# A change to a kernel

A Trainium2 kernel in Tile. Each change is traced through the code before it is run; then its result is given, and at the end why.

## The inputs

From the reference program:

~~~python
kernel_name = 'mk_gnn_resnorm_d1_gnn_r8_dc64ba'
_drawn_inputs = setup_inputs
def setup_inputs(seed: int=0):
    np.random.seed(seed)
    _w = jnp.asarray
    def _rec_inputs():
        import jax
        import jax.numpy as jnp
        _gk = jax.random.key(seed)
        x = -0.001812 + 1 * jax.random.normal(jax.random.fold_in(_gk, 1), (12500, 32), jnp.float32)
        _s = jax.random.randint(jax.random.fold_in(_gk, 2), (200000,), 0, 12500, jnp.int32)
        _d = jax.random.randint(jax.random.fold_in(_gk, 3), (200000,), 0, 12500, jnp.int32)
        _loop = jnp.arange(12500, dtype=jnp.int32)
        src = jnp.concatenate([_s, _d, _loop])
        dst = jnp.concatenate([_d, _s, _loop])
        _o = jnp.argsort(dst, stable=True)
        src = src[_o]
        dst = dst[_o]
        edge_attr_10 = jax.random.uniform(jax.random.fold_in(_gk, 12), (412500, 10), jnp.float32, 0.0, 0.999998)
        edge_attr_3 = 0.00158508 + 0.999651 * jax.random.normal(jax.random.fold_in(_gk, 13), (412500, 3), jnp.float32)
        edge_weight = jax.random.uniform(jax.random.fold_in(_gk, 14), (412500,), jnp.float32, 0.0, 0.999997)
        return (x, src, dst, edge_attr_10, edge_attr_3, edge_weight)
    x, src, dst, edge_attr_10, edge_attr_3, edge_weight = _rec_inputs()
    def _L0_gnn_setup():
        import jax, jax.numpy as jnp
        import numpy as np
        SQRT3 = 3.0 ** 0.5
        def _mlp(emb, w1, w2):
            h = jax.nn.relu(emb @ w1 / jnp.sqrt(jnp.float32(w1.shape[0])))
            return h @ w2 / jnp.sqrt(jnp.float32(w2.shape[0]))
        key = jax.random.key(seed)
        ks = jax.random.split(key, 10)
        N, E = (1250, 20000)
        x = jax.random.normal(ks[0], (N, 32), jnp.float32)
        edge_src = jax.random.randint(ks[1], (E,), 0, N)
        edge_dst = jax.random.randint(ks[2], (E,), 0, N)
        edge_vec = jax.random.normal(ks[3], (E, 3), jnp.float32)
        emb = jax.random.uniform(ks[4], (E, 10), jnp.float32)
        norm = jax.random.uniform(ks[5], (E,), jnp.float32)
        fc1_w1 = jax.random.normal(ks[6], (10, 16), jnp.float32)
        fc1_w2 = jax.random.normal(ks[7], (16, 512), jnp.float32)
        fc2_w1 = jax.random.normal(ks[8], (10, 16), jnp.float32)
        fc2_w2 = jax.random.normal(ks[9], (16, 384), jnp.float32)
        return dict(x=x, edge_src=edge_src, edge_dst=edge_dst, edge_vec=edge_vec, emb=emb, norm=norm, num_nodes=N, fc1_w1=fc1_w1, fc1_w2=fc1_w2, fc2_w1=fc2_w1, fc2_w2=fc2_w2)
    _L0_gnn_all = _L0_gnn_setup()
    _L0_gnn_in = {k: v for k, v in _L0_gnn_all.items() if k in ('fc1_w1', 'fc1_w2', 'fc2_w1', 'fc2_w2')}
    del _L0_gnn_all
    return {'x': x, 'src': src, 'dst': dst, 'edge_attr_10': edge_attr_10, 'edge_attr_3': edge_attr_3, 'edge_weight': edge_weight, 'L0_gnn_fc1_w1': _L0_gnn_in['fc1_w1'], 'L0_gnn_fc1_w2': _L0_gnn_in['fc1_w2'], 'L0_gnn_fc2_w1': _L0_gnn_in['fc2_w1'], 'L0_gnn_fc2_w2': _L0_gnn_in['fc2_w2']}
def setup_inputs(seed=0):
    import zlib
    import numpy as np
    out = dict(_drawn_inputs(seed))
    spreads = {}
    factors = {}
    for name, (base, spread) in spreads.items():
        noise = np.random.default_rng([zlib.crc32(name.encode()), seed]).standard_normal(out[name].shape)
        drawn = base * np.exp(spread * noise) if base else spread * noise
        out[name] = jnp.asarray(drawn.astype(out[name].dtype))
    for name, factor in factors.items():
        out[name] = (out[name] * factor).astype(out[name].dtype)
    return out
~~~

## The kernel

This version passes the check below.

~~~python
from contextlib import ExitStack
from types import SimpleNamespace
import concourse.bass as bass
import concourse.tile as tile
from concourse import mybir
from concourse.masks import make_identity
from concourse._compat import with_exitstack
F32 = mybir.dt.float32
BF16 = mybir.dt.bfloat16
I32 = mybir.dt.int32
AF = mybir.ActivationFunctionType
OP = mybir.AluOpType
AX = mybir.AxisListType
PSUM = bass.MemoryType.PSUM
DRAM = bass.MemoryType.DRAM
P = 128
NJ = 4
NT = 4
BE = P * NT
GE = NJ * BE
C = NJ * NT
WIN = P // NJ
CH = 8
SQRT3 = 3.0**0.5
EPS = 1e-5
@with_exitstack
def gnn(ctx, tc, a, acc):
    nc = tc.nc
    N, D = a["x"].shape
    NG = a["src"].shape[1] // C
    H = 16
    nt, nv, ns, ng, sy = nc.tensor, nc.vector, nc.scalar, nc.gpsimd, nc.sync
    const = ctx.enter_context(tc.tile_pool(name="const", bufs=1))
    dram = ctx.enter_context(tc.tile_pool(name="dram", bufs=1, space=DRAM))
    ident = const.tile([P, P], F32, name="ident")
    make_identity(nc, ident)
    negI = const.tile([P, P], BF16, name="negI")
    nv.tensor_scalar_mul(negI, ident, -1.0)
    r1 = const.tile([P, 4, 4, 8], F32, name="r1")
    nv.memset(r1, 0.0)
    for k in range(4):
        nv.tensor_reduce(r1[:, k, k, :], ident.rearrange("p (h w) -> p w h", w=8), AX.X, OP.add)
    jk = const.tile([P, NJ, 4], F32, name="jk")
    nv.tensor_reduce(jk, ident.rearrange("p (j k u) -> p j k u", j=NJ, k=4), AX.X, OP.add)
    jm = const.tile([P, NJ], F32, name="jm")
    nv.tensor_reduce(jm, jk, AX.X, OP.add)
    r2 = const.tile([P, 2, 2, 2, NJ, 4], F32, name="r2")
    nv.memset(r2, 0.0)
    for w in range(2):
        nv.tensor_add(r2[:, 0, w, w, :, 0], jk[:, :, 0], jk[:, :, 1])
        nv.tensor_copy(r2[:, 0, w, w, :, 1], jk[:, :, 2])
        nv.tensor_copy(r2[:, 0, w, w, :, 2], jk[:, :, 3])
        nv.tensor_add(r2[:, 1, w, w, :, 0], jk[:, :, 0], jk[:, :, 1])
        nv.tensor_add(r2[:, 1, w, w, :, 1], jk[:, :, 2], jk[:, :, 3])
    perm = const.tile([P, NJ, 2, 2, 8], F32, name="perm")
    for q in range(2):
        nv.tensor_copy(perm[:, :, q], ident.rearrange("p (j q k u) -> p j q k u", j=NJ, q=2, k=2)[:, :, 0])
    iota_i = const.tile([P, P], I32, name="iota_i")
    ng.iota(iota_i, pattern=[[1, P]], base=0, channel_multiplier=0)
    iota = const.tile([P, P], F32, name="iota")
    nv.tensor_copy(iota, iota_i)
    lane_i = const.tile([P, 1], I32, name="lane_i")
    ng.iota(lane_i, pattern=[[0, 1]], base=0, channel_multiplier=1)
    lane = const.tile([P, 1], F32, name="lane")
    nv.tensor_copy(lane, lane_i)
    nlane = const.tile([P, 1], F32, name="nlane")
    nv.tensor_copy(nlane, lane)
    for j in range(1, NJ):
        nv.scalar_tensor_tensor(nlane, jm[:, j:j + 1], -float(WIN * j), nlane, op0=OP.mult, op1=OP.add)
    lower = const.tile([P, P], F32, name="lower")
    ng.memset(lower, 1.0)
    ng.affine_select(lower, lower, pattern=[[-1, P]], compare_op=OP.is_ge, fill=0.0, base=0, channel_multiplier=1)
    spare = const.tile([P, 1], F32, name="spare")
    nv.tensor_scalar(spare, lane, float(N), None, op0=OP.add)
    w1bd = const.tile([NJ * 10, 2, H, NJ], F32, name="w1bd")
    wt = const.tile([96, 4, P], BF16, name="wt")
    wl = const.tile([P, 8, 2, 4, 8], BF16, name="wl")
    idx_g = const.tile([P, NG], I32, name="idx_g")
    idx_s = const.tile([P, NG], I32, name="idx_s")
    nw0 = const.tile([P, NG], F32, name="nw0")
    nwoff = const.tile([P, NG], F32, name="nwoff")
    d0 = const.tile([P, NG, NJ], F32, name="d0")
    stray = const.tile([1, 1], I32, name="stray")
    sy.dma_start(acc[0:N, :], a["x"])
    with tc.tile_pool(name="pre", bufs=1) as pre:
        zero = pre.tile([P, D], F32, name="zero")
        nv.memset(zero, 0.0)
        sy.dma_start(acc[N:N + P, :], zero)
        nv.memset(w1bd, 0.0)
        w1t = pre.tile([NJ * 10, 2, H], F32, name="w1t")
        for j in range(NJ):
            for l, w in enumerate((a["fc1_w1"], a["fc2_w1"])):
                sy.dma_start(w1t[j * 10:(j + 1) * 10, l, :], w)
        nv.tensor_scalar_mul(w1t, w1t, 1.0 / 10.0**0.5)
        jten = pre.tile([NJ * 10, NJ], F32, name="jten")
        nv.tensor_reduce(jten, ident[:NJ * 10, :NJ * 10].rearrange("p (j e) -> p j e", e=10), AX.X, OP.add)
        for j in range(NJ):
            nv.tensor_mul(w1bd[:, :, :, j], w1t, jten[:, j:j + 1, None].to_broadcast([NJ * 10, 2, H]))
        def parts(dst, w, shape, tag):
            d = pre.tile(shape, F32, name=f"d{tag}")
            nv.tensor_copy(dst[:, 0], w)
            nv.tensor_sub(d, w, dst[:, 0])
            nv.tensor_copy(dst[:, 1], d)
            nv.tensor_sub(d, d, dst[:, 1])
            nv.tensor_copy(dst[:, 2], d)
        a1 = 1.0 / 32.0**0.5
        wa = pre.tile([16, 4, H, 8], F32, name="wa")
        for ty in range(4):
            sy.dma_start(wa[:, ty], a["fc1_w2"][:, ty * 128:(ty + 1) * 128].rearrange("h (u w) -> u h w", w=8))
        nv.tensor_scalar_mul(wa, wa, 0.25 * a1)
        nv.tensor_scalar_mul(wa[:, 2], wa[:, 2], SQRT3)
        wap = pre.tile([16, 3, 4, P], BF16, name="wap")
        parts(wap, wa.rearrange("u t h w -> u t (h w)"), [16, 4, P], "a")
        was = dram.tile([4, 16, 3, P], BF16, name="was")
        for ty in range(4):
            sy.dma_start(was[ty], wap[:, :, ty, :])
        for ty in range(4):
            b = 0
            for n in (3, 2, 1):
                sy.dma_start(wt[b:b + 16 * n, ty, :], was[ty, :, 0:n, :])
                b += 16 * n
        wb = pre.tile([H, 6, 8, 8], F32, name="wb")
        sy.dma_start(wb.rearrange("h t u w -> h (t u w)"), a["fc2_w2"])
        nv.tensor_scalar_mul(wb, wb, 0.25 * 0.25)
        nv.tensor_scalar_mul(wb[:, 4], wb[:, 4], SQRT3)
        wr = pre.tile([H, 8, 2, 4, 8], F32, name="wr")
        for q, kinds in enumerate(((0, 1, 5, 5), (2, 3, 4, 5))):
            for k, ty in enumerate(kinds):
                nv.tensor_copy(wr[:, :, q, k, :], wb[:, ty].rearrange("h u w -> h w u"))
        wbp = pre.tile([H, 3, 512], BF16, name="wbp")
        parts(wbp, wr.rearrange("h w q k u -> h (w q k u)"), [H, 512], "b")
        wbs = dram.tile([H, 3, 512], BF16, name="wbs")
        sy.dma_start(wbs, wbp)
        b = 0
        wlf = wl.rearrange("p w q k u -> p (w q k u)")
        for n in (3, 3, 2):
            sy.dma_start(wlf[b:b + 16 * n, :], wbs[:, 0:n, :])
            b += 16 * n
        w0 = pre.tile([P, NG], F32, name="w0")
        woff = pre.tile([P, NG], F32, name="woff")
        drow = pre.tile([P, NG, NT, NJ], I32, name="drow")
        sy.dma_start(drow.rearrange("p g t j -> p (g t j)"), a["dst"][0:1, :].to_broadcast([P, NG * C]))
        nv.tensor_copy(d0, drow[:, :, 0, :])
        nv.tensor_scalar_mul(w0, d0[:, :, 0], jm[:, 0:1])
        for j in range(1, NJ):
            nv.scalar_tensor_tensor(w0, d0[:, :, j], jm[:, j:j + 1], w0, op0=OP.mult, op1=OP.add)
        nv.tensor_scalar(w0, w0, nlane, None, op0=OP.add)
        nv.tensor_sub(woff, w0, d0[:, :, 0])
        nv.tensor_scalar_mul(nw0, w0, -1.0)
        nv.tensor_scalar_mul(nwoff, woff, -1.0)
        nv.tensor_scalar(idx_g, w0, float(N - 1), None, op0=OP.min)
        nv.tensor_scalar(idx_s, d0[:, :, 0], lane, None, op0=OP.add)
        dall = pre.tile([P, NG, NT, NJ], I32, name="dall")
        sy.dma_start(dall.rearrange("p g t j -> p (g t j)"), a["dst"])
        dlf = pre.tile([P, NG, NT, NJ], F32, name="dlf")
        nv.tensor_copy(dlf, dall)
        nv.tensor_sub(dlf, dlf, d0[:, :, None, :].to_broadcast([P, NG, NT, NJ]))
        lim = pre.tile([P, 4], F32, name="lim")
        nv.tensor_reduce(lim[:, 0:1], dlf.rearrange("p g t j -> p (g t j)"), AX.X, OP.max)
        nv.tensor_reduce(lim[:, 1:2], woff, AX.X, OP.max)
        nv.tensor_reduce(lim[:, 2:3], dlf.rearrange("p g t j -> p (g t j)"), AX.X, OP.min)
        nv.tensor_reduce(lim[:, 3:4], woff, AX.X, OP.min)
        nv.tensor_scalar(lim[:, 0:1], lim[:, 0:1], WIN - 0.5, None, op0=OP.is_gt)
        nv.tensor_scalar(lim[:, 1:2], lim[:, 1:2], P - 0.5, None, op0=OP.is_gt)
        nv.tensor_scalar(lim[:, 2:4], lim[:, 2:4], -0.5, None, op0=OP.is_lt)
        one = pre.tile([P, 1], F32, name="one")
        nv.memset(one, 1.0)
        with tc.tile_pool(name="pre_ps", bufs=1, space=PSUM) as pps:
            pl = pps.tile([1, 4], F32, name="pl")
            nt.matmul(pl, one, lim, start=True, stop=True)
            out_of = pre.tile([1, 1], F32, name="out_of")
            nv.tensor_reduce(out_of, pl, AX.X, OP.add)
            nv.tensor_copy(stray, out_of)
    def stages(w, ps, dr):
        def chunk(q, n, g0):
            c = n * C
            tb = w.tile([P, CH, 7 * C], F32, name="tb", bufs=2)
            si = w.tile([P, CH * C], I32, name="si", bufs=2)
            v = w.tile([P, 3, CH * C], F32, name="v", bufs=1)
            sq = w.tile([P, 3, CH * C], F32, name="sq", bufs=1)
            n2 = w.tile([P, CH * C], F32, name="n2", bufs=1)
            y = w.tile([P, CH * C], F32, name="y", bufs=1)
            z = w.tile([P, CH * C], F32, name="z", bufs=1)
            q["tb"], q["si"] = tb, si
            n2, y, z = n2[:, :c], y[:, :c], z[:, :c]
            r = tb[:, :n, 0:48].rearrange("p g (k c) -> p k g c", k=3)
            rz = tb[:, :n, 32:48]
            sg = tb[:, :n, 80:96]
            def by_group(x):
                return x.rearrange("p (g c) -> p g c", c=C)
            sy.dma_start(v[:, :, :c], a["vec"][:, :, bass.ds(g0 * C, c)])
            sy.dma_start(tb[:, :n, 96:112], by_group(a["weight"][:, bass.ds(g0 * C, c)]))
            sy.dma_start(si[:, :c], a["src"][:, bass.ds(g0 * C, c)])
            yield
            ns.activation(sq[:, :, :c], v[:, :, :c], AF.Square)
            yield
            ng.tensor_add(n2, sq[:, 0, :c], sq[:, 1, :c])
            yield
            ng.tensor_add(n2, n2, sq[:, 2, :c])
            yield
            ns.activation(z, n2, AF.Sqrt)
            yield
            nv.reciprocal(y, z)
            yield
            ng.tensor_mul(z, n2, y)
            yield
            ng.tensor_mul(z, z, y)
            yield
            nv.tensor_scalar(z, z, -0.5, 1.5, op0=OP.mult, op1=OP.add)
            yield
            ng.tensor_mul(y, y, z)
            yield
            ng.tensor_mul(r, v[:, :, :c].rearrange("p k (g c) -> p k g c", c=C),
                          by_group(y)[:, None].to_broadcast([P, 3, n, C]))
            yield
            nv.tensor_scalar(sg, rz, 0.0, 2.0, op0=OP.is_ge, op1=OP.mult)
            nv.tensor_scalar(sg, sg, -1.0, None, op0=OP.add)
            yield
            ng.tensor_mul(by_group(z), sg, rz)
            yield
            nv.tensor_scalar(z, z, 1.0, None, op0=OP.add)
            nv.reciprocal(y, z)
            yield
            ng.tensor_mul(tb[:, :n, 48:80].rearrange("p g (k c) -> p k g c", k=2), r[:, 0:2],
                          by_group(y)[:, None].to_broadcast([P, 2, n, C]))
        def views(t):
            tb = t["q"]["tb"][:, t["i"], :]
            t["r"] = tb[:, 0:48].rearrange("p (k c) -> p k c", k=3)
            t["p"] = tb[:, 48:80].rearrange("p (k c) -> p k c", k=2)
            t["s"] = tb[:, 80:96]
            t["n"] = tb[:, 96:112]
        def start(t):
            g = t["g"]
            t["xg"] = w.tile([P, C, 2, D], F32, name="xg", bufs=2)
            xw = t["xw"] = w.tile([P, D], F32, name="xw", bufs=3)
            ng.indirect_dma_start(out=xw, out_offset=None, in_=a["x"],
                                  in_offset=bass.IndirectOffsetOnAxis(ap=idx_g[:, g:g + 1], axis=0))
        def gather(t, c):
            i = t["i"] * C + c
            ng.indirect_dma_start(out=t["xg"][:, c, 0, :], out_offset=None, in_=a["x"],
                                  in_offset=bass.IndirectOffsetOnAxis(ap=t["q"]["si"][:, i:i + 1], axis=0))
        def load(t):
            g = t["g"]
            em = t["em"] = w.tile([NJ * 10, BE], F32, name="em", bufs=2)
            sy.dma_start(em, a["emb"][g])
            dt = t["dt"] = w.tile([P, BE], I32, name="dt", bufs=2)
            for j in range(NJ):
                sy.dma_start(dt[j * WIN:(j + 1) * WIN, :], a["dst_t"][g, j:j + 1, :].to_broadcast([WIN, BE]))
        def is_zero(x, y, bias):
            ns.activation(x, y, AF.Abs, bias=bias)
            ns.activation(x, x, AF.Relu, bias=1.0, scale=-1.0)
        def onehot(t):
            g = t["g"]
            oh = t["oh"] = w.tile([P, BE], F32, name="oh", bufs=1)
            is_zero(oh, t["dt"], nw0[:, g:g + 1])
            bd = t["bd"] = w.tile([P, NJ, D], F32, name="bd", bufs=1)
            ng.tensor_mul(bd, t["xw"][:, None, :].to_broadcast([P, NJ, D]), jm[:, :, None].to_broadcast([P, NJ, D]))
        def dest(t):
            px = ps.tile([P, NT, NJ * D], F32, name="px", tag="misc", bufs=2)
            for k in range(NT):
                nt.matmul(px[:, k, :], t["oh"][:, k * P:(k + 1) * P], t["bd"].rearrange("p j d -> p (j d)"), start=True, stop=True)
            ns.activation(t["xg"][:, :, 1, :], px.rearrange("p t (j d) -> p (t j) d", j=NJ), AF.Copy)
        def places(t):
            po = ps.tile([P, NT, P], F32, name="pt", tag="misc", bufs=2)
            for k in range(NT):
                nt.matmul(po[:, k, :], t["oh"][:, k * P:(k + 1) * P], ident, is_transpose=True, start=(k == 0), stop=True,
                          skip_group_check=True)
            oe = t["oe"] = w.tile([P, C, WIN], F32, name="oe", bufs=6)
            ns.activation(oe.rearrange("p c n -> p (c n)"), po.rearrange("p t q -> p (t q)"), AF.Copy)
        def rotate(t, n):
            xg = t["xg"]
            xt = xg.rearrange("p (t j) s d -> p t j s d", t=NT)
            if n == 0:
                t["fe"] = w.tile([P, NT, 4, 2, 8, NJ], F32, name="fe", bufs=2)
                t["m"] = w.tile([P, 3, C * 2, 8], F32, name="m", bufs=1)
            fe, m = t["fe"], t["m"]
            def kind(k):
                return fe[:, :, k].rearrange("p t s u j -> p t j s u")
            al = kind(1).rearrange("p t j s u -> p t j (s u)")
            dd = m[:, 0]
            ddt = dd.rearrange("p (t j s) u -> p t j (s u)", t=NT, s=2)
            ddc = dd.rearrange("p (c s) u -> p c (s u)", s=2)
            pd = m[:, 1:3].rearrange("p k (c s) u -> p k c (s u)", s=2)
            if n == 0:
                ns.activation(kind(0), xt[:, :, :, :, 0:8], AF.Copy)
                for s in range(2):
                    nv.tensor_mul(m.rearrange("p k (c s) u -> p k c s u", s=2)[:, :, :, s],
                                  xg[:, :, s, 8:32].rearrange("p c (k u) -> p k c u", k=3),
                                  t["r"][:, :, :, None].to_broadcast([P, 3, C, 8]))
            elif n == 1:
                nv.tensor_add(m[:, 0], m[:, 0], m[:, 1])
            elif n == 2:
                nv.tensor_add(al, ddt, m[:, 2].rearrange("p (t j s) u -> p t j (s u)", t=NT, s=2))
            elif n == 3:
                nv.tensor_mul(dd.rearrange("p (c s) u -> p c s u", s=2), xg[:, :, :, 24:32],
                              t["s"][:, :, None, None].to_broadcast([P, C, 2, 8]))
            elif n == 4:
                nv.tensor_add(ddt, ddt, al)
            elif n == 5:
                nv.tensor_mul(pd, ddc[:, None].to_broadcast([P, 2, C, 16]), t["p"][:, :, :, None].to_broadcast([P, 2, C, 16]))
            else:
                k = n - 6
                nv.tensor_sub(kind(2 + k), xt[:, :, :, :, 8 + 8 * k:16 + 8 * k],
                              m[:, 1 + k].rearrange("p (t j s) u -> p t j s u", t=NT, s=2))
        def split(pt, f3, lo, k, func=AF.Copy, scale=1.0):
            if k:
                nt.matmul(pt[lo:, :], negI[lo:, lo:], f3[lo:, k - 1, :], start=False, stop=True, skip_group_check=True)
            if func == AF.Copy:
                ns.activation(f3[lo:, k, :], pt[lo:, :], AF.Copy)
            else:
                ns.activation(f3[lo:, k, :], pt[lo:, :], func, scale=scale if k < 2 else 1.0)
        def feat(t, kp, k):
            fe = t["fe"]
            if k == 0:
                t["pf"] = pf = ps.tile([P, BE], F32, name="pf", tag="misc", bufs=2)
                for i in range(NT):
                    src = fe[:, i, 2 * kp:2 * kp + 2].rearrange("p k s u j -> p (k s u j)")
                    nt.matmul(pf[:, i * P:(i + 1) * P], src, ident, is_transpose=True, start=(i == 0), stop=True, skip_group_check=True)
                t["f3"] = w.tile([P, 3, BE], BF16, name="f3", bufs=2)
            split(t["pf"], t["f3"], 0, k)
            if k == 2:
                sc = t["sc", kp] = dr.tile([3, P, BE], BF16, name=f"sc{kp}")
                sy.dma_start(sc.rearrange("a l n -> l a n"), t["f3"])
        def stack(t, kd):
            sc = t["sc", kd // 2]
            k = kd % 2
            st = t["st", kd] = w.tile([96, NJ, BE], BF16, name=f"st{kd}", bufs=2)
            b = 0
            for part, rep in enumerate((3, 2, 1)):
                src = sc[part, k * 64:(k + 1) * 64, :].rearrange("(i j) n -> i (j n)", j=NJ)
                sy.dma_start(st[b:b + 16 * rep].rearrange("p j n -> p (j n)"), src[:, None, :].to_broadcast([16, rep, NJ * BE]))
                b += 16 * rep
        def hidden(t, k):
            if k == 0:
                ph = t["ph"] = ps.tile([P, BE], F32, name="ph", tag="misc", bufs=2)
                nt.matmul(ph, w1bd.rearrange("p l h j -> p (l h j)"), t["em"], start=True, stop=True)
                t["h3"] = w.tile([P, 3, BE], BF16, name="h3", bufs=1)
            split(t["ph"], t["h3"], 64, k, AF.Relu, 1.0 - 2.0**-8)
            if k == 0:
                h1 = w.tile([64, BE], F32, name="h1", bufs=1)
                ns.activation(h1, t["ph"][0:64, :], AF.Relu)
                s1 = t["s1"] = dr.tile([64, BE], F32, name="s1")
                sy.dma_start(s1, h1)
            if k == 2:
                s2 = t["s2"] = dr.tile([3, 64, BE], BF16, name="s2")
                sy.dma_start(s2.rearrange("a l n -> l a n"), t["h3"][64:128])
        def stack_h(t):
            hr = t["hr"] = w.tile([P, NJ, BE], F32, name="hr", bufs=2)
            sy.dma_start(hr.rearrange("p j n -> p (j n)"),
                         t["s1"].rearrange("(i j) n -> i (j n)", j=NJ)[:, None, :].to_broadcast([16, 8, NJ * BE]))
            h2 = t["h2"] = w.tile([P, NJ, BE], BF16, name="h2", bufs=3)
            b = 0
            for part, rep in enumerate((3, 3, 2)):
                src = t["s2"][part].rearrange("(i j) n -> i (j n)", j=NJ)
                sy.dma_start(h2[b:b + 16 * rep].rearrange("p j n -> p (j n)"), src[:, None, :].to_broadcast([16, rep, NJ * BE]))
                b += 16 * rep
        def first_fill(t, s):
            kp, j = divmod(s, NJ)
            pw = ps.tile([P, 2, BE], F32, name="pw", tag="pw", bufs=2)
            st = [t["st", k] for k in (2 * kp, 2 * kp + 1)]
            if kp == 0:
                for q in range(2):
                    nt.matmul(pw[:, q], wt[:, 2 * q], st[0][:, j], start=True, stop=False)
                    nt.matmul(pw[:, q], wt[:, 2 * q + 1], st[1][:, j], start=False, stop=True)
            else:
                for q in range(2):
                    nt.matmul(pw[:, q], wt[:, 3], st[q][:, j], start=True, stop=True)
            t["pw1", s] = pw
        def first_mul(t, s):
            pw = t.pop(("pw1", s))
            kp, j = divmod(s, NJ)
            pr = w.tile([P, 2, BE], F32, name="p1", bufs=5)
            nv.tensor_mul(pr, pw, t["hr"][:, None, j].to_broadcast([P, 2, BE]))
            t.setdefault("p1", {})[kp, j] = pr
        def first_sum(t, k):
            if k == 0:
                t["pb"] = ps.tile([P, BE], F32, name="pb", bufs=1)
            pb = t["pb"]
            for j in range(NJ):
                nt.matmul(pb[32 * j:32 * j + 32, :], r1[:, k].rearrange("p a b -> p (a b)"), t["p1"][k // 2, j][:, k % 2],
                          start=(k == 0), stop=(k == 3))
        def between(t, k):
            if k == 0:
                g12 = t["g12"] = w.tile([P, 2, BE], F32, name="g12", bufs=2)
                ns.activation(g12[:, 0], t["pb"], AF.Copy)
            else:
                g12 = t["g12"]
                pq = ps.tile([P, BE], F32, name="pq", tag="pb", bufs=1)
                nt.matmul(pq, perm.rearrange("p a b c d -> p (a b c d)"), g12[:, 0], start=True, stop=True)
                ns.activation(g12[:, 1], pq, AF.Copy)
        WS = ((0, 2), (4, 6), (1, 3), (5, 7))
        def second_fill(t, s):
            q, m = divmod(s, 4)
            pw = ps.tile([P, 2, BE], F32, name="pw", tag="pw", bufs=2)
            for i, wi in enumerate(WS[m]):
                for j in range(NJ):
                    nt.matmul(pw[32 * j:32 * j + 32, i], wl[:, wi, q].rearrange("p k u -> p (k u)"), t["h2"][:, j], start=True, stop=True)
            t["pw2", s] = pw
        def second_mul(t, s):
            pw = t.pop(("pw2", s))
            q, m = divmod(s, 4)
            pr = w.tile([P, 2, BE], F32, name="p2", bufs=4)
            nv.tensor_mul(pr, pw, t["g12"][:, None, q].to_broadcast([P, 2, BE]))
            t.setdefault("p2", {})[q, m] = pr
        def second_sum(t, q, v):
            if v == 0:
                t["po", q] = ps.tile([P, BE], F32, name="po", bufs=1)
            po = t["po", q]
            for m in (2 * v, 2 * v + 1):
                for i, wi in enumerate(WS[m]):
                    c = wi // 2
                    nt.matmul(po[32 * c:32 * c + 32, :], r2[:, q, v].rearrange("p a b c -> p (a b c)"), t["p2"][q, m][:, i],
                              start=(v == 0), stop=(v == 1))
            if v == 1:
                if q == 0:
                    t["o"] = w.tile([P, 2, BE], F32, name="o", bufs=2)
                ns.activation(t["o"][:, q], po, AF.Copy)
        def out_t(t, q):
            pe = ps.tile([P, NT, 8, NJ, 4], F32, name="pe", tag="misc", bufs=2)
            for k in range(NT):
                nt.matmul(pe[:, k].rearrange("p w j o -> p (w j o)"), t["o"][:, q, k * P:(k + 1) * P], ident, is_transpose=True,
                          start=(k == 0), stop=True, skip_group_check=True)
            if q == 0:
                t["ms"] = w.tile([P, 5, C, 8], F32, name="ms", bufs=2)
                t["ce"] = w.tile([P, 3, C, 8], F32, name="ce", bufs=1)
                t["th"] = w.tile([P, 2, C, 8], F32, name="th", bufs=1)
            def ev(dst, o, f):
                ns.activation(dst.rearrange("p (t j) w -> p t j w", t=NT), pe[:, :, :, :, o].rearrange("p t w j -> p t j w"), f)
            if q == 0:
                ev(t["th"][:, 1], 0, AF.Tanh)
                ev(t["ce"][:, 0], 1, AF.Copy)
                ev(t["ce"][:, 1], 2, AF.Copy)
            else:
                ev(t["th"][:, 0], 0, AF.Tanh)
                ev(t["ce"][:, 2], 1, AF.Copy)
        def back(t, n):
            ce, ms = t["ce"], t["ms"]
            if n == 0:
                t["tw"] = w.tile([P, 3, C, 8], F32, name="tw", bufs=1)
                t["td"] = w.tile([P, 2, C, 8], F32, name="td", bufs=1)
            tw, td = t["tw"], t["td"]
            r, sg = t["r"], t["s"]
            if n == 0:
                nv.tensor_mul(tw[:, 0:2], ce[:, 0:2], t["p"][:, :, :, None].to_broadcast([P, 2, C, 8]))
            elif n == 1:
                nv.tensor_add(td[:, 0], tw[:, 0], tw[:, 1])
            elif n == 2:
                nv.tensor_sub(td[:, 1], td[:, 0], ce[:, 2])
            elif n == 3:
                nv.tensor_mul(tw, td[:, 1, None].to_broadcast([P, 3, C, 8]), r[:, :, :, None].to_broadcast([P, 3, C, 8]))
            elif n == 4:
                nv.tensor_sub(ms[:, 2:4], ce[:, 0:2], tw[:, 0:2])
            elif n == 5:
                nv.tensor_mul(td[:, 0], td[:, 0], sg[:, :, None].to_broadcast([P, C, 8]))
            elif n == 6:
                nv.scalar_tensor_tensor(ms[:, 4], td[:, 0], -1.0, tw[:, 2], op0=OP.mult, op1=OP.subtract)
            elif n == 7:
                nv.tensor_mul(ms[:, 0:2], t["th"], t["n"][:, None, :, None].to_broadcast([P, 2, C, 8]))
            else:
                nv.tensor_mul(ms[:, 2:5], ms[:, 2:5], ms[:, 0, None].to_broadcast([P, 3, C, 8]))
        def shift(t):
            sh = t["sh"] = w.tile([P, P], F32, name="sh", bufs=1)
            is_zero(sh, iota, nwoff[:, t["g"]:t["g"] + 1])
        def add(t, k):
            g = t["g"]
            if k == 0:
                pm = t["pm"] = ps.tile([P, 2, D], F32, name="pm", tag="misc", bufs=2)
                for i in range(NT):
                    for j in range(NJ):
                        nt.matmul(pm[32 * j:32 * j + 32, 0, :], t["oe"][:, i * NJ + j, :], t["ms"][:, 1:5, i * NJ + j, :],
                                  start=(i == 0), stop=(i == NT - 1))
                sm = t["sm"] = w.tile([P, D], F32, name="sm", bufs=2)
                ns.activation(sm, pm[:, 0, :], AF.Copy)
            elif k == 1:
                pm = t["pm"]
                nt.matmul(pm[:, 1, :], t["sh"], t["sm"], start=True, stop=True)
                tot = t["tot"] = w.tile([P, D], F32, name="tot", bufs=2)
                ns.activation(tot, pm[:, 1, :], AF.Copy)
            else:
                ng.indirect_dma_start(out=acc, out_offset=bass.IndirectOffsetOnAxis(ap=idx_s[:, g:g + 1], axis=0),
                                      in_=t["tot"], in_offset=None, compute_op=OP.add)
        def load_any(i):
            q = {}
            for _ in chunk(q, 1, i):
                pass
            t = {"g": i, "i": 0, "q": q}
            views(t)
            di = w.tile([P, C], I32, name="di")
            sy.dma_start(di, a["dst"][:, bass.ds(i * C, C)])
            em = t["em"] = w.tile([NJ * 10, BE], F32, name="em", bufs=2)
            sy.dma_start(em, a["emb"][bass.ds(i, 1)].rearrange("o e n -> (o e) n"))
            xg = t["xg"] = w.tile([P, C, 2, D], F32, name="xg", bufs=2)
            for c in range(C):
                for s, idx in enumerate((q["si"], di)):
                    ng.indirect_dma_start(out=xg[:, c, s, :], out_offset=None, in_=a["x"],
                                          in_offset=bass.IndirectOffsetOnAxis(ap=idx[:, c:c + 1], axis=0))
            t["df"] = w.tile([P, C], F32, name="df")
            nv.tensor_copy(t["df"], di)
            return t
        def add_any(t):
            df = t["df"]
            for c in range(C):
                pr = ps.tile([P, P], F32, name="pr", tag="misc")
                nt.transpose(pr, df[:, c:c + 1].to_broadcast([P, P]), ident)
                sel = w.tile([P, P], F32, name="sel")
                cnt = w.tile([P, 1], F32, name="cnt")
                nv.scalar_tensor_tensor(sel, pr, df[:, c:c + 1], lower, op0=OP.is_equal, op1=OP.mult, accum_out=cnt)
                pm = ps.tile([P, D], F32, name="pa", tag="misc")
                nt.matmul(pm, sel, t["ms"][:, 1:5, c, :], start=True, stop=True)
                tot = w.tile([P, D], F32, name="tota")
                ns.activation(tot, pm, AF.Copy)
                off = w.tile([P, 1], F32, name="off")
                nv.tensor_sub(off, spare, df[:, c:c + 1])
                nv.scalar_tensor_tensor(off, cnt, 1.5, off, op0=OP.is_gt, op1=OP.mult)
                row = w.tile([P, 1], I32, name="row")
                nv.tensor_add(row, off, df[:, c:c + 1])
                ng.indirect_dma_start(out=acc, out_offset=bass.IndirectOffsetOnAxis(ap=row, axis=0),
                                      in_=tot, in_offset=None, compute_op=OP.add)
        return SimpleNamespace(**{k: v for k, v in locals().items() if callable(v)})
    def windows(f):
        jobs = []
        def at(g, off, fn, *args):
            jobs.append((S * g + off, len(jobs), fn, args))
        S = 16
        for g in range(NG):
            if g % CH == 0:
                q = {}
                n = min(CH, NG - g)
                steps = f.chunk(q, n, g)
                for i in range(15):
                    at(g, -66 if i == 0 else -62 + 1.25 * i, next, steps, None)
            t = {"g": g, "i": g % CH, "q": q}
            at(g, -34, f.views, t)
            at(g, -46, f.start, t)
            for c in range(C):
                at(g, -45.9 + c, f.gather, t, c)
            at(g, -34, f.load, t)
            at(g, -28.5, f.onehot, t)
            at(g, -27.5, f.dest, t)
            for n in range(8):
                at(g, -25.5 + n, f.rotate, t, n)
            for k in range(3):
                at(g, -15.5 + k, f.feat, t, 0, k)
                at(g, -14.4 + k, f.hidden, t, k)
                at(g, -11.5 + k, f.feat, t, 1, k)
            for k in range(2):
                at(g, -12 + k, f.stack, t, k)
                at(g, -8 + k, f.stack, t, 2 + k)
            at(g, -10, f.stack_h, t)
            for s in range(8):
                at(g, 2 * s, f.first_mul, t, s)
                at(g, 2 * s - 1.1, f.first_fill, t, s)
                at(g, 19 + 2 * s, f.second_mul, t, s)
                at(g, 19 + 2 * s - 1.1, f.second_fill, t, s)
            for k in range(4):
                at(g, (7.3, 8.3, 15.3, 16.3)[k], f.first_sum, t, k)
                at(g, (22.3, 26.3, 30.3, 34.3)[k], f.second_sum, t, k // 2, k % 2)
            at(g, 16.4, f.between, t, 0)
            at(g, 20.3, f.between, t, 1)
            at(g, 42.5, f.out_t, t, 0)
            at(g, 43.5, f.out_t, t, 1)
            for n in range(9):
                at(g, 44.6 + n, f.back, t, n)
            at(g, 50.7, f.shift, t)
            at(g, -26.4, f.places, t)
            at(g, 55.5, f.add, t, 0)
            at(g, 56.5, f.add, t, 1)
            at(g, 58, f.add, t, 2)
        for _, _, fn, args in sorted(jobs, key=lambda j: j[:2]):
            fn(*args)
    def anywhere(f):
        with tc.For_i(0, NG, 1) as i:
            t = f.load_any(i)
            for n in range(8):
                f.rotate(t, n)
            for k in range(3):
                f.feat(t, 0, k)
            for k in range(3):
                f.feat(t, 1, k)
            for k in range(3):
                f.hidden(t, k)
            for k in range(4):
                f.stack(t, k)
            f.stack_h(t)
            for s in range(8):
                f.first_fill(t, s)
                f.first_mul(t, s)
                if s % 4 == 3:
                    f.first_sum(t, s // 4 * 2)
                    f.first_sum(t, s // 4 * 2 + 1)
            f.between(t, 0)
            f.between(t, 1)
            for s in range(8):
                f.second_fill(t, s)
                f.second_mul(t, s)
                if s % 2:
                    f.second_sum(t, s // 4, s % 4 // 2)
            f.out_t(t, 0)
            f.out_t(t, 1)
            for n in range(9):
                f.back(t, n)
            f.add_any(t)
    def pools(body):
        with ExitStack() as e:
            body(stages(e.enter_context(tc.tile_pool(name="w", bufs=2)),
                        e.enter_context(tc.tile_pool(name="ps", bufs=2, space=PSUM)),
                        e.enter_context(tc.tile_pool(name="dr", bufs=3, space=DRAM))))
    n_stray = nc.values_load(stray, min_val=0, max_val=4 * P)
    with tc.If(n_stray == 0) as cmp:
        pools(windows)
    with cmp.Else():
        pools(anywhere)
def layer_norm(tc, acc, out):
    nc = tc.nc
    N, D = out.shape
    NP = max(p for p in range(1, P + 1) if N % p == 0)
    NB = N // NP
    with tc.tile_pool(name="fin", bufs=1) as fin:
        xs = fin.tile([NP, NB, D], F32, name="xs")
        xf = xs.rearrange("p n d -> p (n d)")
        nc.sync.dma_start(xf, acc[0:N, :].rearrange("(p n) d -> p (n d)", p=NP))
        m = fin.tile([NP, NB], F32, name="m")
        nc.vector.tensor_reduce(m, xs, AX.X, OP.add)
        nc.vector.tensor_scalar_mul(m, m, 1.0 / D)
        nc.vector.tensor_sub(xs, xs, m[:, :, None].to_broadcast([NP, NB, D]))
        sq = fin.tile([NP, NB, D], F32, name="sq")
        nc.vector.tensor_mul(sq, xs, xs)
        v = fin.tile([NP, NB], F32, name="v")
        nc.vector.tensor_reduce(v, sq, AX.X, OP.add)
        nc.vector.tensor_scalar(v, v, 1.0 / D, EPS, op0=OP.mult, op1=OP.add)
        s = fin.tile([NP, NB], F32, name="s")
        y = fin.tile([NP, NB], F32, name="y")
        nc.scalar.activation(s, v, AF.Sqrt)
        nc.vector.reciprocal(y, s)
        nc.vector.tensor_mul(s, v, y)
        nc.vector.tensor_mul(s, s, y)
        nc.vector.tensor_scalar(s, s, -0.5, 1.5, op0=OP.mult, op1=OP.add)
        nc.vector.tensor_mul(y, y, s)
        nc.vector.tensor_mul(xs, xs, y[:, :, None].to_broadcast([NP, NB, D]))
        nc.sync.dma_start(out.rearrange("(p n) d -> p (n d)", p=NP), xf)
def program(tc, a, out):
    N, D = out.shape
    with tc.manual_schedule():
        with tc.tile_pool(name="acc", bufs=1, space=DRAM) as pool:
            acc = pool.tile([N + P, D], F32, name="acc")
            gnn(tc, a, acc)
            layer_norm(tc, acc, out)
def layout(x, src, dst, edge_attr_10, edge_attr_3, edge_weight,
           L0_gnn_fc1_w1, L0_gnn_fc1_w2, L0_gnn_fc2_w1, L0_gnn_fc2_w2):
    import numpy as np
    n = len(src)
    ng = -(-n // GE)
    fill = ng * GE - n
    def groups(a, last=True):
        a = np.asarray(a)
        pad = np.repeat(a[-1:], fill, 0) if last else np.zeros((fill,) + a.shape[1:], a.dtype)
        return np.concatenate([a, pad]).reshape((ng, NJ, NT, P) + a.shape[1:])
    def cols(a):
        return np.ascontiguousarray(np.moveaxis(a, (3, 0, 2, 1), (0, -3, -2, -1))).reshape(P, *a.shape[4:], -1)
    x = np.asarray(x)
    d = groups(dst)
    return {
        "x": np.ascontiguousarray(x[:, columns()]),
        "src": cols(groups(src)),
        "dst": cols(d),
        "dst_t": d.reshape(ng, NJ, BE),
        "emb": np.ascontiguousarray(groups(edge_attr_10).reshape(ng, NJ, BE, 10).swapaxes(2, 3)).reshape(ng, NJ * 10, BE),
        "vec": cols(groups(edge_attr_3)),
        "weight": cols(groups(edge_weight, False)),
        "fc1_w1": np.ascontiguousarray(L0_gnn_fc1_w1),
        "fc1_w2": np.ascontiguousarray(L0_gnn_fc1_w2),
        "fc2_w1": np.ascontiguousarray(L0_gnn_fc2_w1),
        "fc2_w2": np.ascontiguousarray(L0_gnn_fc2_w2),
    }
def columns():
    return [*range(8)] + [8 + 3 * u + k for k in range(3) for u in range(8)]
def unlayout(o):
    import numpy as np
    return np.ascontiguousarray(o[:, np.argsort(columns())])
def kernel(x, src, dst, edge_attr_10, edge_attr_3, edge_weight,
           L0_gnn_fc1_w1, L0_gnn_fc1_w2, L0_gnn_fc2_w1, L0_gnn_fc2_w2):
    import concourse.bacc as bacc
    from concourse.bass_utils import run_bass_kernel_spmd
    arrays = layout(x, src, dst, edge_attr_10, edge_attr_3, edge_weight,
                    L0_gnn_fc1_w1, L0_gnn_fc1_w2, L0_gnn_fc2_w1, L0_gnn_fc2_w2)
    nc = bacc.Bacc("TRN2", target_bir_lowering=False, num_devices=1)
    args = {name: nc.dram_tensor(name, a.shape, mybir.dt.from_np(a.dtype), kind="ExternalInput").ap()
            for name, a in arrays.items()}
    out = nc.dram_tensor("out", x.shape, F32, kind="ExternalOutput").ap()
    with tile.TileContext(nc) as tc:
        program(tc, args, out)
    return unlayout(run_bass_kernel_spmd(nc, [arrays], core_ids=[0]).results[0]["out"])
~~~

## The check

Each version is built for the chip and then run in the instruction-level simulator with its race detector on. The run must end, and the outputs must be finite and agree with the reference within bounds. A version can fail by a data race, a semaphore race, a deadlock, NaN or inf, wrong values, a read of memory that it has not written, or a refusal by the build. The simulator fills memory that was never written with NaN and refuses most reads of bytes that still belong to an earlier tile. Tile gives a tile its slot at its first write; tiles of one tag take their slots in the order in which the code first writes them, while other ready work may be reordered; a deadlock over slots is found when the kernel is built.

## Change 1, to the kernel above

~~~diff
--- before.py
+++ after.py
@@ -422,8 +422,8 @@
                           start=(k == 0), stop=True, skip_group_check=True)
             if q == 0:
                 t["ms"] = w.tile([P, 5, C, 8], F32, name="ms", bufs=2)
-                t["ce"] = w.tile([P, 3, C, 8], F32, name="ce", bufs=1)
-                t["th"] = w.tile([P, 2, C, 8], F32, name="th", bufs=1)
+                t["ce"] = w.tile([P, 3, C, 8], F32, name="ce", bufs=2)
+                t["th"] = w.tile([P, 2, C, 8], F32, name="th", bufs=2)
             def ev(dst, o, f):
                 ns.activation(dst.rearrange("p (t j) w -> p t j w", t=NT), pe[:, :, :, :, o].rearrange("p t w j -> p t j w"), f)
             if q == 0:
@@ -530,42 +530,42 @@
                 for i in range(15):
                     at(g, -66 if i == 0 else -62 + 1.25 * i, next, steps, None)
             t = {"g": g, "i": g % CH, "q": q}
-            at(g, -34, f.views, t)
-            at(g, -46, f.start, t)
+            at(g, -42, f.views, t)
+            at(g, -41, f.start, t)
             for c in range(C):
-                at(g, -45.9 + c, f.gather, t, c)
-            at(g, -34, f.load, t)
-            at(g, -28.5, f.onehot, t)
-            at(g, -27.5, f.dest, t)
+                at(g, -40.9 + c, f.gather, t, c)
+            at(g, -33, f.load, t)
+            at(g, -24.5, f.onehot, t)
+            at(g, -21.5, f.dest, t)
+            at(g, -19.8, f.places, t)
             for n in range(8):
-                at(g, -25.5 + n, f.rotate, t, n)
+                at(g, -19.5 + n, f.rotate, t, n)
             for k in range(3):
-                at(g, -15.5 + k, f.feat, t, 0, k)
-                at(g, -14.4 + k, f.hidden, t, k)
-                at(g, -11.5 + k, f.feat, t, 1, k)
+                at(g, -18.4 + k, f.hidden, t, k)
+                at(g, -15.6 + 2 * k, f.feat, t, 0, k)
+                at(g, (-10.4, -9.4, -7.4)[k], f.feat, t, 1, k)
             for k in range(2):
-                at(g, -12 + k, f.stack, t, k)
-                at(g, -8 + k, f.stack, t, 2 + k)
-            at(g, -10, f.stack_h, t)
+                at(g, -9.5 + k, f.stack, t, k)
+                at(g, -4.5 + k, f.stack, t, 2 + k)
+            at(g, -14, f.stack_h, t)
             for s in range(8):
                 at(g, 2 * s, f.first_mul, t, s)
                 at(g, 2 * s - 1.1, f.first_fill, t, s)
                 at(g, 19 + 2 * s, f.second_mul, t, s)
                 at(g, 19 + 2 * s - 1.1, f.second_fill, t, s)
             for k in range(4):
-                at(g, (7.3, 8.3, 15.3, 16.3)[k], f.first_sum, t, k)
-                at(g, (22.3, 26.3, 30.3, 34.3)[k], f.second_sum, t, k // 2, k % 2)
-            at(g, 16.4, f.between, t, 0)
-            at(g, 20.3, f.between, t, 1)
-            at(g, 42.5, f.out_t, t, 0)
-            at(g, 43.5, f.out_t, t, 1)
+                at(g, (7.3, 9.3, 15.3, 17.3)[k], f.first_sum, t, k)
+                at(g, (22.3, 27.3, 30.3, 35.3)[k], f.second_sum, t, k // 2, k % 2)
+            at(g, 17.4, f.between, t, 0)
+            at(g, 24.3, f.between, t, 1)
+            at(g, 28.6, f.out_t, t, 0)
+            at(g, 37.2, f.out_t, t, 1)
             for n in range(9):
-                at(g, 44.6 + n, f.back, t, n)
-            at(g, 50.7, f.shift, t)
-            at(g, -26.4, f.places, t)
-            at(g, 55.5, f.add, t, 0)
-            at(g, 56.5, f.add, t, 1)
-            at(g, 58, f.add, t, 2)
+                at(g, 38.6 + 0.9 * n, f.back, t, n)
+            at(g, 48.7, f.shift, t)
+            at(g, 50.3, f.add, t, 0)
+            at(g, 51.5, f.add, t, 1)
+            at(g, 53, f.add, t, 2)
         for _, _, fn, args in sorted(jobs, key=lambda j: j[:2]):
             fn(*args)
     def anywhere(f):
~~~

### Trace

1. The diff, hunk by hunk.
 - Hunk 1: `ce` and `th` go from `bufs=1` to `bufs=2` (SBUF pool `w`).
 - Hunk 2, front: new offsets for `views`, `start`, `gather`, `load`, `onehot`, `dest`, `places`, `rotate`, `hidden`, `feat`, `stack`, `stack_h`. SBUF tags: `xg`, `xw`, `em`, `dt`, `oh`, `bd`, `oe`, `fe`, `m`, `f3`, `h3`, `h1`, `st*`, `hr`, `h2`, and PSUM `misc`.
 - Hunk 2, middle: `first_sum`, `second_sum`, `between`. Tags: PSUM `pb` and `po`, and SBUF `p1`, `p2`, `g12`, `o`.
 - Hunk 2, back: `out_t`, `back`, `shift`, `add`. Tags: `misc`, `ce`, `th`, `tw`, `td`, `ms`, `sm`, `tot`, `sh`.
 Jobs are sorted on `S * g + off` with `S = 16`, under `tc.manual_schedule()`. There are 412500 edges and GE = 2048, so NG = 202.

2. Growth of `ce` and `th`. `ce` is 3*16*8*4 = 1536 bytes and `th` is 1024 bytes per partition, so 2560 more. No total is formed for so small a growth. Lifetimes: `ce` is written from 28.6 and last read by `back` n=4 at 38.6+3.6 = 42.2; `th` is read at n=7, 44.9. The tiles of g+2 are written at 60.6. Two slots suffice.

3. Does a view come before its data exists? `chunk` sets `q["tb"]` at -66 and `views` runs at -42, even for the chunk's first group. The chunk's last step is at -62+17.5 = -44.5. `gather` c=0 at -40.9 reads `si`, loaded at -66. `rotate` n=0 at -19.5 reads `t["r"]`, written earlier. For g0+7 the last read of `tb` is at 112+44.9 = 156.9, and the chunk two later starts at 256-66 = 190. Closed.

4. Front SBUF rings.
 - `xg` (2): first write -40.9, last read `rotate` n=7 at -12.5; g+2 writes at -8.9. Good.
 - `xw` (3): -41 to -24.5; g+3 at 7. `dt` (2): -33 to -24.5; `em` (2): -33 to -18.4; g+2 at -1.
 - `oh` (1): -24.5 to `places` -19.8; g+1 at -8.5. `bd` ends at -21.5.
 - `fe` (2): -19.5 to `feat` 1,0 at -10.4. Kinds 0 and 1 are done by n=2 at -17.5, before `feat` 0,0 at -15.6; kinds 2 and 3 by -12.5, before -10.4.
 - `stack_h` at -14 follows `hidden` k=2 at -16.4. `stack` 0 at -9.5 follows `feat` 0,2 at -11.6; `stack` 2 at -4.5 follows `feat` 1,2 at -7.4.
 - `h2` (3): -14 to `second_fill` s=7 at 31.9; g+3 at 34, a margin of 2.1. `hr` (2): to 14, next 18.
 - `oe` (6): -19.8 to 50.3, a span of 70.1 against 96.
 None of these reverses.

5. PSUM `misc`, two slots, taken modulo 16: `pf` of kp 0 [0.4, 4.4]; `pm` [2.3, 3.5]; `pe` q=1 5.2; `pf` of kp 1 [5.6, 8.6]; `px` 10.5; `pt` 12.2; `pe` q=0 12.6; `ph` [13.6, 15.6]; then 16.4 again. Each third tile begins after the tile two before it ended: 5.2 after 4.4, 5.6 after 3.5, 12.2 after 8.6, 18.3 after 15.6. At most two are live, so this ring is sound.

6. Product rings. `p1` (5): s=5 at 10 needs s=0, last read by `first_sum` k=1 at 9.3. The next group's s=1, at 18, needs s=4, read by k=3 at 17.3. Both hold. `p2` (4): s=4 at 27 needs s=0 (22.3); s=6 at 31 needs s=2 (27.3); the next s=2 at 39 needs s=6 (35.3). `po` (1): 22.3 to 27.3, 30.3 to 35.3, then 38.3. `o` is written at 27.3 and 35.3 and read at 28.6 and 37.2. All in order.

7. PSUM tag `pb`, one slot. The lines are `t["pb"] = ps.tile([P, BE], F32, name="pb", bufs=1)` and `pq = ps.tile([P, BE], F32, name="pq", tag="pb", bufs=1)`. Do they share one slot? Banks: `misc` 2*1, `pw` 2*2, `po` 1, `pb` 1, making 8, all that the Trainium skill's PSUM page gives. A separate slot for `pq` would need nine, so the passing build proves the sharing.
 Before the change: `pb(g)` [7.3, 16.4], `pq(g)` 20.3, `pb(g+1)` from 23.3. No overlap.
 After the change: `pb(0)` is written at 7.3 and read by `between` 0 at 17.4. `pb(1)` is first written at 16+7.3 = 23.3, with later sums at 25.3, 31.3 and 33.3 and its read at 33.4. `between(0, 1)`, which writes `pq(0)`, is at 24.3, inside that lifetime. The middle pair g=100 gives 1623.3 for `pb(101)`, 1624.3 for `pq(100)`, and 1633.4 for the release. Only the last group, g=201, has no successor and escapes.

8. Is the overlap a real cycle? The `pq(0)` matmul needs the slot that `pb(1)` holds until its `ns.activation(g12[:, 0], t["pb"], AF.Copy)` has read it. That read needs `first_sum` k=2 and k=3 of group 1, matmuls at 31.3 and 33.3, behind `pq(0)` on the same TensorE queue. The Trainium skill's TensorE page says MATMULs start and complete in program order, so in code order this never resolves.

9. Could reordering ahead of `pq(0)` free it? `first_sum(1, 2)` needs `p1[1, j]` for s=4..7, hence `first_fill(1, 7)` at 28.9. Tag `pw` has two slots, filled in the order first s=5 (24.9), second(0) s=4 (25.9), first s=6 (26.9), second(0) s=5 (27.9), first s=7 (28.9). Second s=5 needs the slot of second s=4, released by `second_mul(0, 4)` at 27. With q=1 that reads `t["g12"][:, None, q]`, which is `g12[:, 1]`, copied from `pq(0)`. First s=7 comes behind second s=5 in the tag. So the release of `pb(1)` depends on `pq(0)` even with other work reordered: a closed cycle.

10. Remaining places. `back` n=0 at 38.6 follows `out_t` q=1 at 37.2. `tw` and `td` (1) run 38.6 to about 44, next at 54.6. `ms` is finished at 45.8 and read at 50.3. `sh` is written at 48.7 and read at 51.5. `tot` is written at 51.5 and scattered at 53. `anywhere` calls its jobs in its own unchanged order. No second fault appears.

11. Weighing. The front and back moves hold, with `h2` and `p1` the tightest. Moving `between` 1 from 20.3 to 24.3, past the next group's `first_sum` at 23.3, reverses two tiles on a one-slot PSUM tag and closes a slot cycle, from groups 0 and 1 on. It does not depend on data, since the `windows` branch is built in any case. The forecast is a deadlock over the `pb` slot, to be found when the kernel is built.

Verdict before the run: it deadlocks (chance of passing: 3 in 100).

### Result

The version deadlocked.

~~~text
DeadlockException: Deadlock detected!
Tile pq_965 (needed by I-966, InstMatmult from kernel.py::389) is waiting for a slot of tag 'pb' of pool 'ps' (bufs=1); all of that tag's slots are held by pb_937.
Tile xg_1281 (needed by I-1288, InstDMACopy from kernel.py::240) is waiting for a slot of tag 'xg' (without tag= or offset=, a tile's tag is its name) of pool 'w' (bufs=2); all of that tag's slots are held by xg_672, xg_929.
If the tiles on a line above must be live at the same time, raise bufs= for their tag or give some of them another tag.
  line 690, in kernel: with tile.TileContext(nc) as tc:
~~~

## Trying a fix

Steps 7 to 9 found this fault: `pq_965`, needed by I-966, is the `pq` tile of `between` 1 at 24.3, and `pb_937` is the next group's `pb` from 23.3. The `xg` line likely follows from that block. `pq` must precede 23.3.

~~~diff
--- before.py
+++ after.py
@@ -558,5 +558,5 @@
                 at(g, (22.3, 27.3, 30.3, 35.3)[k], f.second_sum, t, k // 2, k % 2)
             at(g, 17.4, f.between, t, 0)
-            at(g, 24.3, f.between, t, 1)
+            at(g, 21.3, f.between, t, 1)
             at(g, 28.6, f.out_t, t, 0)
             at(g, 37.2, f.out_t, t, 1)
~~~

The `pb` slot is now held by `pb` from 7.3 to 17.4, by `pq` at 21.3, and by the next `pb` from 23.3. `second_mul` s=4 at 27 still finds `g12[:, 1]` written. The other rings keep their order; `p1`, `p2` and `misc` recount cleanly. The 2560 added bytes of `ce` and `th` bring the constants and pool `w` to roughly 208700 bytes per partition, under 208 KiB. A pass is likely, with space the main risk. Chance of passing: 92 in 100.

The patched version passed the check.

The run confirms the order in tag `pb` and, with it, that the other offsets moved by change 1 pass together; no hunk was tested alone, and the patched version was not run on a chip. The patch cures the fault. It gives up 3 of the 4 units by which `between` 1 had moved. The pass shows that the space suffices, not the forecast's rough byte total. The code shows no further place to mend.

## Why change 1 failed

The deciding rule comes from the check's description: tiles of one tag are first written in code order, and a deadlock over slots is found at the build. A first write must therefore follow the release of the slot, and that release must not depend on the waiting tile. Before change 1 the order protected these lines: `between` 1 at 20.3 preceded the next group's `first_sum` at 23.3.

On a chip. The build stops while the instructions are being ordered, so no program exists and nothing reaches a chip.

The trace in hindsight. The trace's forecast was right. Step 7 decided it, and step 9 closed the cycle under reordering. Two statements are inexact. Step 9 says that second s=5 needs the slot of second s=4; with other work reordered it could take the slot of the next group's first s=6, but first s=7 would then wait for second s=4 or s=5, and both wait for `pq`, so the cycle stands. Step 11 calls `h2` and `p1` the tightest of the front and back moves; `p1` has a margin of 0.7, but step 5's `misc` margin, 5.2 after 4.4, is 0.8 against 2.1 for `h2`. Recounted and confirmed: 1623.3, 1624.3 and 1633.4 for groups 100 and 101, and the `pw` order 24.9 to 28.9. Step 4's order for `xg` holds in code order, so the message's `xg` line does not refute it. The patched version keeps all the other offsets of change 1, so its pass supports steps 2 to 6 and 10 at those offsets, taken together.

To carry over. When a software-pipelined schedule moves a stage, list the tile names that share each tag and check, with the group stride added, that each first write still comes after the release of a slot of that tag. Where one does not, follow whether the release of the held slots depends on the waiting tile; if it does, the build deadlocks.
